# DLRM tower: reordered step plan, earlier dense split, and an on-chip path for the last chunk's Gram values

A Trainium2 kernel in raw Bass, reviewed for correctness before it was run.

## The reference

~~~python
import numpy as np
import jax
import jax.numpy as jnp
def _softmax(x, axis=-1):
    return jax.nn.softmax(x, axis=axis)
def _gelu(x):
    return jax.nn.gelu(x, approximate=True)
def _silu(x):
    return jax.nn.silu(x)
def _sigmoid(x):
    return jax.nn.sigmoid(x)
def _layernorm(x, axis=-1, eps=1e-05):
    m = jnp.mean(x, axis=axis, keepdims=True)
    v = jnp.var(x, axis=axis, keepdims=True)
    return (x - m) / jnp.sqrt(v + eps)
def _scatter_add(tgt, idx, src, axis=0):
    return tgt.at[idx].add(src)
def _segment_sum(src, seg, n):
    return jax.ops.segment_sum(src, seg, n)
kernel_name = 'mk_dlrm_tower_d1_rec_r8_4ed4d6'
def setup_inputs(seed: int=0):
    np.random.seed(seed)
    _w = jnp.asarray
    def _rec_inputs():
        import jax
        import jax.numpy as jnp
        _tk = jax.random.key(seed)
        ids = jnp.stack([jax.random.randint(jax.random.fold_in(_tk, 200 + f), (2048,), 0, v, jnp.int32) for f, v in enumerate([12500, 1000, 1250, 1000, 1000, 1000, 1000, 12500, 12500, 125000, 1000, 1250, 1000, 12500, 1000, 1250, 1000, 1000, 12500, 12500, 1000, 12500, 12500, 1000, 1250, 1000])], axis=1)
        tbl_0 = 0.05 * jax.random.normal(jax.random.fold_in(_tk, 500 + 0), (12500, 128), jnp.float32)
        tbl_1 = 0.05 * jax.random.normal(jax.random.fold_in(_tk, 500 + 1), (1000, 128), jnp.float32)
        tbl_2 = 0.05 * jax.random.normal(jax.random.fold_in(_tk, 500 + 2), (1250, 128), jnp.float32)
        tbl_3 = 0.05 * jax.random.normal(jax.random.fold_in(_tk, 500 + 3), (1000, 128), jnp.float32)
        tbl_4 = 0.05 * jax.random.normal(jax.random.fold_in(_tk, 500 + 4), (1000, 128), jnp.float32)
        tbl_5 = 0.05 * jax.random.normal(jax.random.fold_in(_tk, 500 + 5), (1000, 128), jnp.float32)
        tbl_6 = 0.05 * jax.random.normal(jax.random.fold_in(_tk, 500 + 6), (1000, 128), jnp.float32)
        tbl_7 = 0.05 * jax.random.normal(jax.random.fold_in(_tk, 500 + 7), (12500, 128), jnp.float32)
        tbl_8 = 0.05 * jax.random.normal(jax.random.fold_in(_tk, 500 + 8), (12500, 128), jnp.float32)
        tbl_9 = 0.05 * jax.random.normal(jax.random.fold_in(_tk, 500 + 9), (125000, 128), jnp.float32)
        tbl_10 = 0.05 * jax.random.normal(jax.random.fold_in(_tk, 500 + 10), (1000, 128), jnp.float32)
        tbl_11 = 0.05 * jax.random.normal(jax.random.fold_in(_tk, 500 + 11), (1250, 128), jnp.float32)
        tbl_12 = 0.05 * jax.random.normal(jax.random.fold_in(_tk, 500 + 12), (1000, 128), jnp.float32)
        tbl_13 = 0.05 * jax.random.normal(jax.random.fold_in(_tk, 500 + 13), (12500, 128), jnp.float32)
        tbl_14 = 0.05 * jax.random.normal(jax.random.fold_in(_tk, 500 + 14), (1000, 128), jnp.float32)
        tbl_15 = 0.05 * jax.random.normal(jax.random.fold_in(_tk, 500 + 15), (1250, 128), jnp.float32)
        tbl_16 = 0.05 * jax.random.normal(jax.random.fold_in(_tk, 500 + 16), (1000, 128), jnp.float32)
        tbl_17 = 0.05 * jax.random.normal(jax.random.fold_in(_tk, 500 + 17), (1000, 128), jnp.float32)
        tbl_18 = 0.05 * jax.random.normal(jax.random.fold_in(_tk, 500 + 18), (12500, 128), jnp.float32)
        tbl_19 = 0.05 * jax.random.normal(jax.random.fold_in(_tk, 500 + 19), (12500, 128), jnp.float32)
        tbl_20 = 0.05 * jax.random.normal(jax.random.fold_in(_tk, 500 + 20), (1000, 128), jnp.float32)
        tbl_21 = 0.05 * jax.random.normal(jax.random.fold_in(_tk, 500 + 21), (12500, 128), jnp.float32)
        tbl_22 = 0.05 * jax.random.normal(jax.random.fold_in(_tk, 500 + 22), (12500, 128), jnp.float32)
        tbl_23 = 0.05 * jax.random.normal(jax.random.fold_in(_tk, 500 + 23), (1000, 128), jnp.float32)
        tbl_24 = 0.05 * jax.random.normal(jax.random.fold_in(_tk, 500 + 24), (1250, 128), jnp.float32)
        tbl_25 = 0.05 * jax.random.normal(jax.random.fold_in(_tk, 500 + 25), (1000, 128), jnp.float32)
        _rk = jax.random.fold_in(_tk, 7)
        r_dense_features = -0.000520686 + 1.00062 * jax.random.normal(jax.random.fold_in(_rk, 101), (2048, 128), jnp.float32)
        W_top1 = 0.0405887 * jax.random.normal(jax.random.fold_in(_tk, 801), (607, 512), jnp.float32)
        W_top2 = 0.0441942 * jax.random.normal(jax.random.fold_in(_tk, 802), (512, 256), jnp.float32)
        W_top3 = 0.0625 * jax.random.normal(jax.random.fold_in(_tk, 803), (256, 1), jnp.float32)
        b_top1 = jnp.zeros((512,), jnp.float32)
        b_top2 = jnp.zeros((256,), jnp.float32)
        return (r_dense_features, ids, tbl_0, tbl_1, tbl_2, tbl_3, tbl_4, tbl_5, tbl_6, tbl_7, tbl_8, tbl_9, tbl_10, tbl_11, tbl_12, tbl_13, tbl_14, tbl_15, tbl_16, tbl_17, tbl_18, tbl_19, tbl_20, tbl_21, tbl_22, tbl_23, tbl_24, tbl_25, W_top1, b_top1, W_top2, b_top2, W_top3)
    r_dense_features, ids, tbl_0, tbl_1, tbl_2, tbl_3, tbl_4, tbl_5, tbl_6, tbl_7, tbl_8, tbl_9, tbl_10, tbl_11, tbl_12, tbl_13, tbl_14, tbl_15, tbl_16, tbl_17, tbl_18, tbl_19, tbl_20, tbl_21, tbl_22, tbl_23, tbl_24, tbl_25, W_top1, b_top1, W_top2, b_top2, W_top3 = _rec_inputs()
    def _L0_rec_setup():
        import jax, jax.numpy as jnp
        import numpy as np
        B, F, D = (2048, 26, 128)
        key = jax.random.key(seed)
        k1, k2 = jax.random.split(key)
        dense_features = jax.random.normal(k1, (B, D), dtype=jnp.float32)
        sparse_values = jax.random.normal(k2, (B, F, D), dtype=jnp.float32)
        return {'dense_features': dense_features, 'sparse_values': sparse_values}
    _L0_rec_all = _L0_rec_setup()
    _L0_rec_in = {k: v for k, v in _L0_rec_all.items() if k in ()}
    del _L0_rec_all
    return {'r_dense_features': r_dense_features, 'ids': ids, 'tbl_0': tbl_0, 'tbl_1': tbl_1, 'tbl_2': tbl_2, 'tbl_3': tbl_3, 'tbl_4': tbl_4, 'tbl_5': tbl_5, 'tbl_6': tbl_6, 'tbl_7': tbl_7, 'tbl_8': tbl_8, 'tbl_9': tbl_9, 'tbl_10': tbl_10, 'tbl_11': tbl_11, 'tbl_12': tbl_12, 'tbl_13': tbl_13, 'tbl_14': tbl_14, 'tbl_15': tbl_15, 'tbl_16': tbl_16, 'tbl_17': tbl_17, 'tbl_18': tbl_18, 'tbl_19': tbl_19, 'tbl_20': tbl_20, 'tbl_21': tbl_21, 'tbl_22': tbl_22, 'tbl_23': tbl_23, 'tbl_24': tbl_24, 'tbl_25': tbl_25, 'W_top1': W_top1, 'b_top1': b_top1, 'W_top2': W_top2, 'b_top2': b_top2, 'W_top3': W_top3}
def reference(r_dense_features, ids, tbl_0, tbl_1, tbl_2, tbl_3, tbl_4, tbl_5, tbl_6, tbl_7, tbl_8, tbl_9, tbl_10, tbl_11, tbl_12, tbl_13, tbl_14, tbl_15, tbl_16, tbl_17, tbl_18, tbl_19, tbl_20, tbl_21, tbl_22, tbl_23, tbl_24, tbl_25, W_top1, b_top1, W_top2, b_top2, W_top3):
    import jax
    import jax.numpy as jnp
    def _L0_rec_ref(dense_features, sparse_values):
        import jax, jax.numpy as jnp
        import numpy as np
        B, F, D = (2048, 26, 128)
        sd = jnp.einsum('bfd,bd->bf', sparse_values, dense_features)
        ss = jnp.einsum('bfd,bgd->bfg', sparse_values, sparse_values)
        iu, ju = jnp.triu_indices(F, k=1)
        pairs = ss[:, iu, ju]
        return jnp.concatenate([dense_features, sd, pairs], axis=1)
    e = jnp.stack([tbl_0[ids[:, 0]], tbl_1[ids[:, 1]], tbl_2[ids[:, 2]], tbl_3[ids[:, 3]], tbl_4[ids[:, 4]], tbl_5[ids[:, 5]], tbl_6[ids[:, 6]], tbl_7[ids[:, 7]], tbl_8[ids[:, 8]], tbl_9[ids[:, 9]], tbl_10[ids[:, 10]], tbl_11[ids[:, 11]], tbl_12[ids[:, 12]], tbl_13[ids[:, 13]], tbl_14[ids[:, 14]], tbl_15[ids[:, 15]], tbl_16[ids[:, 16]], tbl_17[ids[:, 17]], tbl_18[ids[:, 18]], tbl_19[ids[:, 19]], tbl_20[ids[:, 20]], tbl_21[ids[:, 21]], tbl_22[ids[:, 22]], tbl_23[ids[:, 23]], tbl_24[ids[:, 24]], tbl_25[ids[:, 25]]], axis=1)
    z = _L0_rec_ref(r_dense_features, e)
    z = z.reshape(z.shape[0], -1)
    h = jnp.concatenate([z, r_dense_features], axis=1)
    h = jnp.maximum(h @ W_top1 + b_top1, 0.0)
    h = jnp.maximum(h @ W_top2 + b_top2, 0.0)
    y = h @ W_top3
    return y
_drawn_inputs = setup_inputs
def setup_inputs(seed=0):
    import zlib
    import numpy as np
    out = dict(_drawn_inputs(seed))
    spreads = {'b_top1': (0.0, 0.1), 'b_top2': (0.0, 0.1)}
    factors = {}
    for name, (base, spread) in spreads.items():
        noise = np.random.default_rng([zlib.crc32(name.encode()), seed]).standard_normal(out[name].shape)
        drawn = base * np.exp(spread * noise) if base else spread * noise
        out[name] = jnp.asarray(drawn.astype(out[name].dtype))
    for name, factor in factors.items():
        out[name] = (out[name] * factor).astype(out[name].dtype)
    return out
~~~

## The kernel before

This version passed the check below.

~~~python
from contextlib import ExitStack
from itertools import accumulate
import concourse.bass as bass
from concourse import mybir
B, F, D = 2048, 26, 128
H1, H2 = 512, 256
NPAIR = F * (F - 1) // 2
ONE_HOT = (1, 3, 4, 5, 6, 10, 12, 14, 16)
ROWS = 1000
GATHERED = tuple(f for f in range(F) if f not in ONE_HOT)
NO, NG = len(ONE_HOT), len(GATHERED)
COLUMNS = GATHERED + ONE_HOT
CH = 256
NCH = B // CH
TILES = CH // 128
GROUPS = CH // 4
FW = F + 1
KT = 8
KP = ROWS // KT
SPLIT = KP // 16 * 16
TILE_W = 128 * FW
ET_TILES = 3
PHASE = (
    "O4 Z0 Z1 G4 G5 G6 G7 X0 Z2 W0 T0 O5 K0 T1 D0 D1 O6 K1 D2 D3 T2 D4 D5 O7 K2 T3 D6 D7 D8 O8 T4 M0 G0 "
    "G1 G2 G3 T5 O0 T6 Y0 O1 T7 O2 T8 O3 T9").split()
LAST = (
    "O4 Z0 Z1 G4 G5 G6 G7 X0 Z2 W0 T0 O5 K0 T1 D0 D1 O6 K1 D2 D3 T2 D4 D5 O7 K2 T3 D6 D7 D8 O8 T4 M0 G0 "
    "G1 G2 G3 T5 T6 Y0 T7 T8 T9").split()
TAIL = (
    "Z0 Z1 Z2 G4 G5 G6 G7 W0 X0 D0 D1 D2 D3 D4 D5 D6 D7 D8 K0 K1 K2 M0 Y0").split()
END = (
    "X0 Z0 K0 Z1 K1 Z2 K2 M0 Y0").split()
AHEAD = 4
LAST_WRITES, LAST_READS = ("SSAA", "SASASASAS")
G_STEPS = 8
def later(kind, n):
    if kind == "O" and n < AHEAD:
        return 1
    if kind in "ZXKMY":
        return -2
    return -1 if kind in "WDZXKMYy" or kind == "G" and n >= G_STEPS // 2 else 0
PLAN = [(step[0].upper(), p + later(step[0], int(step[1:])), int(step[1:])) for p in range(-1, NCH + 2)
        for step in (PHASE if p < NCH - 1 else LAST if p < NCH else TAIL if p == NCH else END)
        if 0 <= p + later(step[0], int(step[1:])) < NCH]
SIZES = (4, 4, 3, 3, 3)
FIELD_AT = list(accumulate(SIZES, initial=0))
TR_TABLES = max(SIZES)
TR_HALF = len(SIZES)
TR_SLOTS = TILES * TR_HALF
PAIRS = (NO + 1) // 2
G_BANKS = 4
G_GROUPS = GROUPS // G_BANKS
ID_RING = 2
OH_RING = 14
ROW_RING = 6
STAGES = 6
def ends_pair(n):
    return n % 2 == 1 or n == NO - 1
STARTED = [x for x in PLAN if x[0] == "T" or x[0] == "O" and x[2] % 2 == 0]
SLOT = {x: i for i, x in enumerate(STARTED)}
EMPTIED = {(kind, c, n - n % 2 if kind == "O" else n): i for i, (kind, c, n) in enumerate(
    x for x in PLAN if x[0] == "T" or x[0] == "O" and ends_pair(x[2]))}
BLOCKS = ((6, 4, 0, 0), (14, 4, 0, 80), (10, 4, 1, 0), (0, 2, 1, 64), (22, 2, 1, 116), (24, 2, 1, 124),
          (2, 2, 2, 0), (4, 2, 2, 48), (18, 4, 2, 92))
KZ = 3
ZW = KZ * 128
W_READY = 1 + 2 * (KZ + 2)
BIAS_ROW = ZW - 1
QUARTERS = 4
ET_BANKS = 4
LANDED = [16 * sum(block[2] == part for block in BLOCKS) for part in range(KZ)]
def z_inputs():
    rows = [-1] * ZW
    for i0, n, part, at in BLOCKS:
        for j in range(i0 + 1, FW):
            for i in range(i0, i0 + n):
                r = part * 128 + at + (j - i0 - 1) * n + i - i0
                if j == F:
                    rows[r] = D + COLUMNS[i]
                elif j > i:
                    a, b = sorted((COLUMNS[i], COLUMNS[j]))
                    rows[r] = D + F + a * (F - 1) - a * (a - 1) // 2 + b - a - 1
    return rows
def rows_use(c, n):
    i = c * TR_SLOTS + n
    landed = sum(16 * SIZES[j % TR_HALF] for j in range(i % ROW_RING, i + 1, ROW_RING))
    return i % ROW_RING, landed
def wait(eng, sem, value):
    if value > 0:
        eng.wait_ge(sem, value)
def dlrm_tower(nc, dense_t, ids_gather, ids_one_hot, tables, w1_dense, w1_z, w2, b2, w3, out):
    f32, f32r, i32 = mybir.dt.float32, mybir.dt.float32r, mybir.dt.int32
    ALU, ACT = mybir.AluOpType, mybir.ActivationFunctionType
    ctx = ExitStack()
    with ctx:
        def sb(name, shape, dt=f32):
            return ctx.enter_context(nc.sbuf_tensor(name, shape, dt))
        def banks(name, n):
            return [ctx.enter_context(nc.psum_tensor(f"{name}{i}", [128, 512], f32)) for i in range(n)]
        def sem(name):
            return ctx.enter_context(nc.semaphore(name))
        ident = sb("ident", [128, 128])
        first_row = sb("first_row", [128, 1])
        table_hi = sb("table_hi", [128, NO, KT, D], f32r)
        table_lo = sb("table_lo", [128, NO, KT, D], f32r)
        idx = sb("idx", [128, NCH * TILES * NG], i32)
        rows = sb("rows", [128, ROW_RING, TR_TABLES, D])
        idb = sb("idb", [128, ID_RING, 2, CH], i32)
        one_hot = sb("one_hot", [128, OH_RING, CH], f32r)
        xt = [sb(f"xt{i}", [128, CH]) for i in range(2)]
        et = sb("et", [128, ET_TILES * TILE_W])
        gram = sb("gram", [128, GROUPS * F])
        zt_raw = sb("zt_raw", [128, KZ, CH])
        x_parts = [sb(f"x_{part}", [128, CH], f32r) for part in ("hi", "lo")]
        zt_parts = [sb(f"zt_{part}", [128, KZ, CH], f32r) for part in ("hi", "lo")]
        h1_parts = [sb(f"h1_{part}", [128, H1 // 128, CH], f32r) for part in ("hi", "lo")]
        h2 = sb("h2", [128, H2 // 128, CH])
        y = h2[0:1, 0, :]
        spare = et[:, (ET_TILES - 1) * TILE_W:]
        raw = sb("raw", [128, 2560])
        W = KT * D
        staging = [spare[:, i * W:(i + 1) * W] for i in range(3)] + [raw[:, 0:W], raw[:, W:2 * W], gram[:, 0:W]]
        table = [staging[n % STAGES].rearrange("p (k d) -> p k d", k=KT) for n in range(NO)]
        flat_h2, flat_z = [t[:, :, :].rearrange("p a b -> p (a b)") for t in (h2, zt_raw)]
        w1_raw = [flat_h2, flat_z[:, 0:H1], raw[:, 0:H1], raw[:, H1:2 * H1]]
        w1_again = raw[:, 2 * H1:3 * H1]
        w2_raw = raw[:, 3 * H1:5 * H1]
        w1_parts = [sb(f"w1_{part}", [128, 1 + KZ, H1], f32r) for part in ("hi", "lo")]
        w2_parts = [sb(f"w2_{part}", [128, H1 // 128, H2], f32r) for part in ("hi", "lo")]
        w3s = sb("w3s", [128, H2 // 128])
        b2s = sb("b2s", [128, H2 // 128])
        gram_rows = nc.dram_tensor("gram_rows", (F, F, QUARTERS, GROUPS), f32).ap()
        et_ps = banks("et_ps", ET_BANKS)
        g_ps = banks("g_ps", 2)
        m_ps = banks("m_ps", 2)
        idx_in = [sem(f"idx_in{i}") for i in range(2)]
        idb_in = [sem(f"idb_in{i}") for i in range(ID_RING)]
        table_in = [sem(f"table_in{n}") for n in range(NO)]
        xt_in = [sem(f"xt_in{i}") for i in range(2)]
        w_in = [sem(f"w_in{i}") for i in range(KZ + 3)]
        consts = sem("consts")
        table_hi_done = sem("table_hi_done")
        table_lo_done = sem("table_lo_done")
        w_ready = sem("w_ready")
        one_set = sem("one_set")
        z_in = [sem(f"z_in{n}") for n in range(KZ)]
        written = sem("written")
        g_cleared = sem("g_cleared")
        rows_in = [sem(f"rows_in{j}") for j in range(ROW_RING)]
        oh_ready = sem("oh_ready")
        oh_used = sem("oh_used")
        t_done = sem("t_done")
        et_copied = sem("et_copied")
        xt_copied = sem("xt_copied")
        g_done = sem("g_done")
        g_copied = sem("g_copied")
        zt_hi_done = sem("zt_hi_done")
        zt_split = sem("zt_split")
        x_hi_done = sem("x_hi_done")
        x_split = sem("x_split")
        h1_sums = sem("h1_sums")
        h1_hi_done = sem("h1_hi_done")
        h1_split = sem("h1_split")
        h2_sums = sem("h2_sums")
        h2_done = sem("h2_done")
        y_sums = sem("y_sums")
        y_copied = sem("y_copied")
        y_out = sem("y_out")
        waits_apart = sem("waits_apart")
        block = ctx.enter_context(nc.Block())
        def apart(eng):
            eng.sem_inc(waits_apart, 1)
        def et_tile(tile):
            return et[:, tile % ET_TILES * TILE_W:(tile % ET_TILES + 1) * TILE_W]
        def et_fields(tile, f, n):
            return et_tile(tile).rearrange("d (b f) -> d f b", f=FW)[:, f:f + n, :]
        def write_gram(eng, c, name):
            writes = [q for q in range(QUARTERS) if name == (LAST_WRITES[q] if c == NCH - 1 else "S")]
            if writes:
                eng.wait_ge(g_copied, (c + 1) * G_BANKS)
                for part in range(KZ):
                    wait(eng, z_in[part], c * LANDED[part])
            for q in writes:
                src = gram[32 * q + 1:32 * q + FW, :].rearrange("j (i g) -> j i g", i=F)
                eng.dma_start(gram_rows[:, :, q, :], src).then_inc(written, 16)
        def read_block(eng, c, n, name):
            i0, width, part, at = BLOCKS[n]
            if name == (LAST_READS[n] if c == NCH - 1 else "S"):
                eng.wait_ge(written, (c + 1) * 16 * QUARTERS)
                wait(eng, zt_split, c * KZ)
                if part == KZ - 1:
                    eng.wait_ge(one_set, 1)
                src = gram_rows[i0:F, i0:i0 + width].rearrange("j i q g -> j i (q g)")
                eng.dma_start(zt_raw[at:at + width * (F - i0), part, :], src).then_inc(z_in[part], 16)
        @block.sync
        def _(sp):
            def load_ids(pair):
                c, i = divmod(pair, PAIRS)
                before, half = divmod(pair - ID_RING, PAIRS)
                wait(sp, oh_ready, (before * NO + min(2 * half + 2, NO)) * KT)
                n = min(2, NO - 2 * i)
                src = ids_one_hot[c:c + 1, 2 * i:2 * i + n, :]
                sp.dma_start(idb[:, pair % ID_RING, 0:n, :], src.broadcast_to([128, n, CH]))\
                    .then_inc(idb_in[pair % ID_RING], 16)
            def load_dense(c):
                wait(sp, xt_copied, c - 1)
                wait(sp, x_split, c - 1)
                sp.dma_start(xt[c % 2][:, :], dense_t[:, c * CH:(c + 1) * CH]).then_inc(xt_in[c % 2], 16)
            first = TILES * NG
            sp.dma_start(idx[:, 0:first], ids_gather[:, 0:first]).then_inc(idx_in[0], 16)
            load_ids(0)
            for n, f in enumerate(ONE_HOT):
                if n >= STAGES:
                    sp.wait_ge(table_lo_done, n - STAGES + 1)
                src = tables[f].rearrange("(p k) d -> p k d", k=KT)
                sp.dma_start(table[n][0:SPLIT], src[0:SPLIT]).then_inc(table_in[n], 16)
                sp.dma_start(table[n][SPLIT:KP], src[SPLIT:KP]).then_inc(table_in[n], 16)
                if n == 1:
                    load_ids(1)
                if n == 4:
                    load_dense(0)
                if n in (5, 7, NO - 1):
                    load_ids({5: 2, 7: 3}.get(n, PAIRS - 1))
            loaded = PAIRS
            sp.dma_start(idx[:, first:], ids_gather[:, first:]).then_inc(idx_in[1], 16)
            load_dense(1)
            sp.wait_ge(table_lo_done, 5)
            sp.dma_start(w1_raw[0], w1_dense[0:D, :]).then_inc(w_in[0], 16)
            sp.dma_start(w1_again, w1_dense[D:, :]).then_inc(w_in[0], 16)
            for k in range(KZ):
                sp.dma_start(w1_raw[1 + k], w1_z[k * 128:(k + 1) * 128, :]).then_inc(w_in[1 + k], 16)
            sp.dma_start(w2_raw.rearrange("p (k n) -> p k n", n=H2), w2.rearrange("(k p) n -> p k n", p=128))\
                .then_inc(w_in[KZ + 1], 16)
            sp.dma_start(b2s[:, :], b2).then_inc(w_in[KZ + 2], 16)
            sp.dma_start(w3s[:, :], w3).then_inc(w_in[KZ + 2], 16)
            for kind, c, n in PLAN:
                if kind == "O" and ends_pair(n):
                    pair = c * PAIRS + n // 2 + ID_RING
                    if loaded <= pair < NCH * PAIRS:
                        load_ids(pair)
                        if pair % PAIRS == 0 and pair // PAIRS >= 2:
                            load_dense(pair // PAIRS)
                if kind == "W":
                    write_gram(sp, c, "S")
                if kind == "D":
                    read_block(sp, c, n, "S")
        @block.gpsimd
        def _(pool):
            nc.gpsimd.memset(ident[:, :], 0.0).then_inc(consts, 1)
            nc.gpsimd.iota(first_row[:, :], [[0, 1]], base=0, channel_multiplier=KT,
                           allow_small_or_imprecise_dtypes=True).then_inc(consts, 1)
            pool.wait_ge(consts, 2)
            nc.gpsimd.affine_select(out=ident[:, :], in_=ident[:, :], compare_op=ALU.not_equal, fill=1.0,
                                    base=0, pattern=[[-1, 128]], channel_multiplier=1).then_inc(consts, 1)
            pool.wait_ge(idx_in[0], 16)
            for i in range(NCH * TR_SLOTS):
                if i == TR_SLOTS:
                    pool.wait_ge(idx_in[1], 16)
                wait(pool, t_done, i - ROW_RING + 1)
                apart(pool)
                tile, j = divmod(i, TR_HALF)
                for n in range(SIZES[j]):
                    k = FIELD_AT[j] + n
                    nc.gpsimd.indirect_dma_start(
                        out=rows[:, i % ROW_RING, n, :], out_offset=None, in_=tables[GATHERED[k]],
                        in_offset=bass.IndirectOffsetOnAxis(idx[:, tile * NG + k:tile * NG + k + 1], 0))\
                        .then_inc(rows_in[i % ROW_RING], 16)
        @block.scalar
        def _(act):
            def table_hi_part(n):
                act.wait_ge(table_in[n], 32)
                nc.scalar.copy(table_hi[0:KP, n], table[n][0:KP]).then_inc(table_hi_done, 1)
            for n in range(STAGES):
                table_hi_part(n)
            for kind, c, n in PLAN:
                if kind == "O" and n == 0:
                    wait(act, g_done, (c - 1) * G_BANKS + G_BANKS // 2)
                    if c == 1:
                        act.wait_ge(table_lo_done, NO)
                    act.wait_ge(xt_in[c % 2], (c // 2 + 1) * 16)
                    for t in range(TILES):
                        last = nc.scalar.copy(et_fields(TILES * c + t, F, 1)[:, 0, :].rearrange("d (q g) -> d q g", q=4),
                                              xt[c % 2][:, :].rearrange("d (q t g) -> d t q g", q=4, t=TILES)[:, t])
                    last.then_inc(xt_copied, 1)
                if kind == "O" and ends_pair(n):
                    act.wait_ge(oh_used, (c * NO + n + 1) * KT)
                    held = n % 2 + 1
                    src = et_ps[SLOT["O", c, n - n % 2] % ET_BANKS][:, 0:held * CH]\
                        .rearrange("d (f t b) -> d t f b", f=held, t=TILES)
                    for t in range(TILES):
                        last = nc.scalar.copy(et_fields(TILES * c + t, NG + n - n % 2, held), src[:, t])
                    last.then_inc(et_copied, 1)
                if kind == "O" and c == 0 and n + STAGES < NO:
                    table_hi_part(n + STAGES)
                if kind == "T":
                    act.wait_ge(t_done, c * TR_SLOTS + n + 1)
                    tile, j = divmod(c * TR_SLOTS + n, TR_HALF)
                    src = et_ps[SLOT["T", c, n] % ET_BANKS][:, 0:SIZES[j] * 128]
                    nc.scalar.copy(et_fields(tile, FIELD_AT[j], SIZES[j]),
                                   src.rearrange("d (f b) -> d f b", f=SIZES[j])).then_inc(et_copied, 1)
                if kind == "G" and n % 2 == 1:
                    bank = n // 2
                    act.wait_ge(g_done, c * G_BANKS + bank + 1)
                    if c == 0 and n == 1:
                        act.wait_ge(table_lo_done, NO)
                    if c > 0 and n == 1:
                        act.wait_ge(written, c * 16 * QUARTERS)
                    dst = gram[:, :].rearrange("p (f g) -> p g f", f=F)[:, bank * G_GROUPS:(bank + 1) * G_GROUPS, :]
                    src = g_ps[bank % 2][:, 0:G_GROUPS * F].rearrange("p (g f) -> p g f", f=F)
                    nc.scalar.copy(dst, src).then_inc(g_copied, 1)
                if kind == "W":
                    write_gram(act, c, "A")
                if kind == "D":
                    read_block(act, c, n, "A")
                if kind == "Z":
                    act.wait_ge(z_in[n], (c + 1) * LANDED[n])
                    if c == 0:
                        act.wait_ge(w_ready, W_READY)
                    wait(act, h1_sums, 2 * c)
                    nc.scalar.copy(zt_parts[0][:, n, :], zt_raw[:, n, :]).then_inc(zt_hi_done, 1)
                if kind == "K" and n == KZ - 1:
                    if c == 0:
                        act.wait_ge(w_ready, W_READY)
                        act.wait_ge(w_in[KZ + 2], 32)
                    wait(act, h2_sums, c)
                    for half in range(2):
                        act.wait_ge(h1_sums, 2 * c + half + 1)
                        nc.scalar.activation(h1_parts[0][:, 2 * half:2 * half + 2, :],
                                             m_ps[half][:, :].rearrange("p (m b) -> p m b", m=2), ACT.Relu)\
                            .then_inc(h1_hi_done, 1)
                if kind == "M":
                    act.wait_ge(h2_sums, c + 1)
                    wait(act, y_out, c * 16)
                    for m in range(2):
                        last = nc.scalar.activation(h2[:, m, :], m_ps[0][:, m * CH:(m + 1) * CH], ACT.Relu,
                                                    bias=b2s[:, m:m + 1])
                    last.then_inc(h2_done, 1)
                if kind == "Y":
                    act.wait_ge(y_sums, c + 1)
                    nc.scalar.copy(y, m_ps[1][0:1, 0:CH]).then_inc(y_copied, 1)
                    act.wait_ge(y_copied, c + 1)
                    act.dma_start(out[:, c * CH:(c + 1) * CH], y).then_inc(y_out, 16)
            act.wait_ge(y_out, NCH * 16)
        @block.vector
        def _(dve):
            for bank in g_ps:
                nc.vector.memset(bank[:, 0:G_GROUPS * F], 0.0).then_inc(g_cleared, 1)
            def split_parts(parts, src, hi_done, count, done):
                hi, lo = parts
                nc.vector.tensor_copy(hi, src).then_inc(hi_done, 1)
                dve.wait_ge(hi_done, count)
                nc.vector.tensor_tensor(lo, src, hi.bitcast(f32), ALU.subtract).then_inc(done, 1)
            def table_lo_part(n):
                dve.wait_ge(table_hi_done, n + 1)
                nc.vector.tensor_tensor(table_lo[0:KP, n], table[n][0:KP], table_hi[0:KP, n].bitcast(f32),
                                        ALU.subtract).then_inc(table_lo_done, 1)
            def build(unit):
                c, n = divmod(unit, NO)
                pair = c * PAIRS + n // 2
                if n % 2 == 0:
                    dve.wait_ge(idb_in[pair % ID_RING], (pair // ID_RING + 1) * 16)
                for k in range(KT):
                    at = unit * KT + k
                    wait(dve, oh_used, at - OH_RING + 1)
                    nc.vector.tensor_scalar(one_hot[0:KP, at % OH_RING, :], idb[0:KP, pair % ID_RING, n % 2, :],
                                            first_row[0:KP, 0:1], float(k), ALU.subtract, ALU.is_equal)\
                        .then_inc(oh_ready, 1)
                if unit + 1 < NO:
                    table_lo_part(unit + 1)
            def split_x(c):
                wait(dve, h1_sums, 2 * c)
                dve.wait_ge(xt_in[c % 2], (c // 2 + 1) * 16)
                split_parts([t[:, :] for t in x_parts], xt[c % 2][:, :], x_hi_done, c + 1, x_split)
            def split_weights(k):
                if k == 0:
                    dve.wait_ge(w_in[0], 32)
                    nc.vector.tensor_tensor(w1_raw[0], w1_raw[0], w1_again, ALU.add).then_inc(w_ready, 1)
                    dve.wait_ge(w_ready, 1)
                else:
                    dve.wait_ge(w_in[k], 16)
                if k <= KZ:
                    split_parts([t[:, k, :] for t in w1_parts], w1_raw[k], w_ready, 2 * k + 2, w_ready)
                else:
                    split_parts([t[:, :, :] for t in w2_parts], w2_raw.rearrange("p (k n) -> p k n", n=H2),
                                w_ready, 2 * k + 2, w_ready)
            nc.vector.memset(zt_raw[96:128, KZ - 1, :], 1.0).then_inc(one_set, 1)
            dve.wait_ge(consts, 3)
            table_lo_part(0)
            build(0)
            for kind, c, n in PLAN:
                if kind == "O" and c * NO + n + 1 < NCH * NO:
                    build(c * NO + n + 1)
                    if c == 1 and n < KZ + 2:
                        split_weights(n)
                if kind == "G" and c == 0 and n == G_STEPS - 1:
                    split_x(0)
                if kind == "Z":
                    dve.wait_ge(zt_hi_done, c * KZ + n + 1)
                    nc.vector.tensor_tensor(zt_parts[1][:, n, :], zt_raw[:, n, :], zt_parts[0][:, n, :].bitcast(f32),
                                            ALU.subtract).then_inc(zt_split, 1)
                if kind == "K" and n == KZ - 1:
                    for half in range(2):
                        dve.wait_ge(h1_hi_done, 2 * c + half + 1)
                        hi, lo = [t[:, 2 * half:2 * half + 2, :] for t in h1_parts]
                        nc.vector.scalar_tensor_tensor(lo, m_ps[half][:, :].rearrange("p (m b) -> p m b", m=2), 0.0,
                                                       hi.bitcast(f32), ALU.max, ALU.subtract).then_inc(h1_split, 1)
                    if c + 1 < NCH:
                        split_x(c + 1)
        @block.tensor
        def _(pe):
            pe.wait_ge(consts, 3)
            def first_layer(c, k):
                for m in range(4):
                    for a, b in ((0, 0), (1, 0), (0, 1)):
                        rhs = zt_parts[b][:, k - 1, :] if k else x_parts[b][:, :]
                        last = nc.tensor.matmul(m_ps[m // 2][:, m % 2 * CH:(m % 2 + 1) * CH],
                                                w1_parts[a][:, k, m * 128:(m + 1) * 128], rhs,
                                                start=k == m % 2 == 0 and (a, b) == (0, 0),
                                                stop=k == KZ and m % 2 == 1 and (a, b) == (0, 1))
                    if k == KZ and m % 2 == 1:
                        last.then_inc(h1_sums, 1)
            for kind, c, n in PLAN:
                if (kind == "T" or kind == "O" and n % 2 == 0) and SLOT[kind, c, n] >= ET_BANKS:
                    pe.wait_ge(et_copied, EMPTIED[STARTED[SLOT[kind, c, n] - ET_BANKS]] + 1)
                if kind == "T":
                    place, landed = rows_use(c, n)
                    ps = et_ps[SLOT["T", c, n] % ET_BANKS]
                    pe.wait_ge(rows_in[place], landed)
                    for k in range(SIZES[n % TR_HALF]):
                        last = nc.tensor.transpose(ps[:, k * 128:(k + 1) * 128], rows[:, place, k, :], ident[:, :])
                    last.then_inc(t_done, 1)
                if kind == "O":
                    ps = et_ps[SLOT["O", c, n - n % 2] % ET_BANKS]
                    for k in range(KT):
                        at = (c * NO + n) * KT + k
                        pe.wait_ge(oh_ready, at + 1)
                        for part in (table_hi, table_lo):
                            last = nc.tensor.matmul(ps[:, n % 2 * CH:(n % 2 + 1) * CH], part[0:KP, n, k, :],
                                                    one_hot[0:KP, at % OH_RING, :], start=k == 0 and part is table_hi,
                                                    stop=k == KT - 1 and part is table_lo)
                        last.then_inc(oh_used, 1)
                if kind == "G":
                    bank = n // 2
                    if c == 0 and n == 0:
                        pe.wait_ge(g_cleared, 2)
                    if n % (G_STEPS // 2) == 0:
                        slot = (n // (G_STEPS // 2) + 1) * TR_HALF - 1
                        pe.wait_ge(et_copied, max(EMPTIED["T", c, slot], EMPTIED["O", c, (NO - 1) // 2 * 2]) + 1)
                        pe.wait_ge(xt_copied, c + 1)
                    if n % 2 == 0:
                        wait(pe, g_copied, c * G_BANKS + bank - 1)
                    e = et_tile(TILES * c + n // (G_STEPS // 2))
                    for i in range(GROUPS // G_STEPS):
                        grp = n * GROUPS // G_STEPS + i
                        for q in range(4):
                            at, col = (32 * q + grp % 32) * FW, grp % G_GROUPS * F
                            last = nc.tensor.matmul(g_ps[bank % 2][32 * q:32 * q + FW, col:col + F], e[:, at:at + FW],
                                                    e[:, at:at + F], start=True, stop=True)
                    if n % 2 == 1:
                        last.then_inc(g_done, 1)
                if kind == "X":
                    if c == 0:
                        pe.wait_ge(w_ready, W_READY)
                    pe.wait_ge(x_split, c + 1)
                    wait(pe, h1_split, 2 * c)
                    wait(pe, y_copied, c)
                    first_layer(c, 0)
                if kind == "K":
                    pe.wait_ge(zt_split, c * KZ + n + 1)
                    first_layer(c, n + 1)
                if kind == "M":
                    for m in range(2):
                        for k in range(4):
                            if m == 0 and k == 0:
                                pe.wait_ge(h1_split, 2 * c + 1)
                            if m == 0 and k == 2:
                                pe.wait_ge(h1_split, 2 * c + 2)
                            for a, b in ((0, 0), (1, 0), (0, 1)):
                                last = nc.tensor.matmul(m_ps[0][:, m * CH:(m + 1) * CH],
                                                        w2_parts[a][:, k, m * 128:(m + 1) * 128],
                                                        h1_parts[b][:, k, :],
                                                        start=k == 0 and (a, b) == (0, 0),
                                                        stop=k == 3 and (a, b) == (0, 1))
                    last.then_inc(h2_sums, 1)
                if kind == "Y":
                    pe.wait_ge(h2_done, c + 1)
                    for k in range(H2 // 128):
                        last = nc.tensor.matmul(m_ps[1][0:1, 0:CH], w3s[:, k:k + 1], h2[:, k, :],
                                                start=k == 0, stop=k == H2 // 128 - 1)
                    last.then_inc(y_sums, 1)
def kernel(**inputs):
    import numpy as np
    import concourse.bacc as bacc
    from concourse.bass_utils import run_bass_kernel_spmd
    nc = bacc.Bacc("TRN2", target_bir_lowering=False, num_devices=1)
    arrays = {}
    def give(name, a):
        a = np.ascontiguousarray(a)
        arrays[name] = a
        return nc.dram_tensor(name, a.shape, mybir.dt.from_np(a.dtype), kind="ExternalInput").ap()
    ids = np.asarray(inputs["ids"])
    gather = ids[:, list(GATHERED)].reshape(NCH, QUARTERS, TILES, 32, NG).transpose(1, 3, 0, 2, 4)\
        .reshape(128, NCH * TILES * NG)
    one_hot = ids[:, list(ONE_HOT)].reshape(NCH, QUARTERS, TILES, 32, NO).transpose(0, 4, 2, 1, 3).reshape(NCH, NO, CH)
    w1 = np.asarray(inputs["W_top1"])
    z_rows = np.array(z_inputs())
    w1_z = np.zeros((ZW, H1), w1.dtype)
    w1_z[z_rows >= 0] = w1[z_rows[z_rows >= 0]]
    w1_z[BIAS_ROW] = np.asarray(inputs["b_top1"])
    args = [
        give("dense_t", np.asarray(inputs["r_dense_features"]).T),
        give("ids_gather", gather),
        give("ids_one_hot", one_hot),
        [give(f"tbl_{f}_in", np.asarray(inputs[f"tbl_{f}"])) for f in range(F)],
        give("w1_dense", np.concatenate([w1[:D], w1[D + F + NPAIR:]])),
        give("w1_z", w1_z),
        give("w2", np.asarray(inputs["W_top2"])),
        give("b2", np.asarray(inputs["b_top2"]).reshape(H2 // 128, 128).T),
        give("w3", np.asarray(inputs["W_top3"]).reshape(H2 // 128, 128).T),
    ]
    out = nc.dram_tensor("out", (1, B), mybir.dt.float32, kind="ExternalOutput").ap()
    dlrm_tower(nc, *args, out)
    r = run_bass_kernel_spmd(nc, [arrays], core_ids=[0])
    return r.results[0]["out"].reshape(B, 1)
~~~

## The change

The change shortens the end of the pipeline. The last chunk's pair products no longer go through DRAM: TensorE transposes the columns of `gram`, ScalarE and VectorE pack them into row order in a free embedding tile (`turned`), and TensorE transposes them back into PSUM, where the hi/lo split reads them. The plan also spreads the Gram steps between other work, finishes chunk 6 inside the last full phase, and drops the END phase. The dense split for the next chunk is released by a new `x_used` count, so it no longer waits for the whole first layer.

~~~diff
--- before.py
+++ after.py
@@ -20,28 +20,25 @@
 SPLIT = KP // 16 * 16
 TILE_W = 128 * FW
 ET_TILES = 3
 PHASE = (
-    "O4 Z0 Z1 G4 G5 G6 G7 X0 Z2 W0 T0 O5 K0 T1 D0 D1 O6 K1 D2 D3 T2 D4 D5 O7 K2 T3 D6 D7 D8 O8 T4 M0 G0 "
-    "G1 G2 G3 T5 O0 T6 Y0 O1 T7 O2 T8 O3 T9").split()
+    "O4 Z0 Z1 G4 X0 G5 T0 O5 G6 Z2 K0 T1 G7 W0 O6 K1 T2 O7 D0 D1 D2 T3 D3 D4 D5 O8 T4 D6 D7 D8 K2 G0 O0 "
+    "G1 M0 G2 T5 Y0 G3 T6 O1 T7 O2 T8 O3 T9").split()
 LAST = (
-    "O4 Z0 Z1 G4 G5 G6 G7 X0 Z2 W0 T0 O5 K0 T1 D0 D1 O6 K1 D2 D3 T2 D4 D5 O7 K2 T3 D6 D7 D8 O8 T4 M0 G0 "
-    "G1 G2 G3 T5 T6 Y0 T7 T8 T9").split()
+    "O4 Z0 Z1 G4 X0 G5 T0 O5 G6 Z2 K0 T1 G7 W0 O6 K1 T2 O7 D0 D1 D2 T3 D3 D4 D5 O8 T4 D6 D7 D8 K2 G0 T5 "
+    "G1 M0 G2 T6 Y0 G3 z0 z1 x0 k0 T7 z2 k1 k2 T8 m0 y0 T9").split()
 TAIL = (
-    "Z0 Z1 Z2 G4 G5 G6 G7 W0 X0 D0 D1 D2 D3 D4 D5 D6 D7 D8 K0 K1 K2 M0 Y0").split()
-END = (
-    "X0 Z0 K0 Z1 K1 Z2 K2 M0 Y0").split()
+    "G4 G5 x0 G6 G7 A0 A1 A2 A3 V0 A4 A5 z0 V1 A6 V2 z1 k0 z2 k1 k2 m0 y0").split()
 AHEAD = 4
-LAST_WRITES, LAST_READS = ("SSAA", "SASASASAS")
 G_STEPS = 8
 def later(kind, n):
     if kind == "O" and n < AHEAD:
         return 1
     if kind in "ZXKMY":
         return -2
-    return -1 if kind in "WDZXKMYy" or kind == "G" and n >= G_STEPS // 2 else 0
-PLAN = [(step[0].upper(), p + later(step[0], int(step[1:])), int(step[1:])) for p in range(-1, NCH + 2)
-        for step in (PHASE if p < NCH - 1 else LAST if p < NCH else TAIL if p == NCH else END)
+    return -1 if kind in "WDAVZXKMYzxkmy" or kind == "G" and n >= G_STEPS // 2 else 0
+PLAN = [(step[0].upper(), p + later(step[0], int(step[1:])), int(step[1:])) for p in range(-1, NCH + 1)
+        for step in (PHASE if p < NCH - 1 else LAST if p < NCH else TAIL)
         if 0 <= p + later(step[0], int(step[1:])) < NCH]
 SIZES = (4, 4, 3, 3, 3)
 FIELD_AT = list(accumulate(SIZES, initial=0))
 TR_TABLES = max(SIZES)
@@ -65,11 +62,16 @@
 KZ = 3
 ZW = KZ * 128
 W_READY = 1 + 2 * (KZ + 2)
 BIAS_ROW = ZW - 1
+BLOCKS_END = ZW - 4
 QUARTERS = 4
 ET_BANKS = 4
 LANDED = [16 * sum(block[2] == part for block in BLOCKS) for part in range(KZ)]
+LAST_GROUPS = (((6, 7, 8, 9), (0,), "A"), ((14, 15, 16, 17), (1,), "V"), ((10, 11, 12, 13), (2,), "A"),
+               ((0, 1, 22, 23), (3, 4), "V"), ((24, 25, 2, 3), (5, 6), "V"), ((4, 5), (7,), "A"),
+               ((18, 19, 20, 21), (8,), "V"))
+LAST_OF_PART = (1, 4, 6)
 def z_inputs():
     rows = [-1] * ZW
     for i0, n, part, at in BLOCKS:
         for j in range(i0 + 1, FW):
@@ -143,8 +145,13 @@
         table_lo_done = sem("table_lo_done")
         w_ready = sem("w_ready")
         one_set = sem("one_set")
         z_in = [sem(f"z_in{n}") for n in range(KZ)]
+        a_done = sem("a_done")
+        a_copied_act = sem("a_copied_act")
+        a_copied_dve = sem("a_copied_dve")
+        ones_turned = sem("ones_turned")
+        v_done = sem("v_done")
         written = sem("written")
         g_cleared = sem("g_cleared")
         rows_in = [sem(f"rows_in{j}") for j in range(ROW_RING)]
         oh_ready = sem("oh_ready")
@@ -157,8 +164,9 @@
         zt_hi_done = sem("zt_hi_done")
         zt_split = sem("zt_split")
         x_hi_done = sem("x_hi_done")
         x_split = sem("x_split")
+        x_used = sem("x_used")
         h1_sums = sem("h1_sums")
         h1_hi_done = sem("h1_hi_done")
         h1_split = sem("h1_split")
         h2_sums = sem("h2_sums")
@@ -173,26 +181,41 @@
         def et_tile(tile):
             return et[:, tile % ET_TILES * TILE_W:(tile % ET_TILES + 1) * TILE_W]
         def et_fields(tile, f, n):
             return et_tile(tile).rearrange("d (b f) -> d f b", f=FW)[:, f:f + n, :]
-        def write_gram(eng, c, name):
-            writes = [q for q in range(QUARTERS) if name == (LAST_WRITES[q] if c == NCH - 1 else "S")]
-            if writes:
-                eng.wait_ge(g_copied, (c + 1) * G_BANKS)
-                for part in range(KZ):
-                    wait(eng, z_in[part], c * LANDED[part])
-            for q in writes:
+        def write_gram(eng, c):
+            eng.wait_ge(g_copied, (c + 1) * G_BANKS)
+            for part in range(KZ):
+                wait(eng, z_in[part], c * LANDED[part])
+            for q in range(QUARTERS):
                 src = gram[32 * q + 1:32 * q + FW, :].rearrange("j (i g) -> j i g", i=F)
                 eng.dma_start(gram_rows[:, :, q, :], src).then_inc(written, 16)
-        def read_block(eng, c, n, name):
+        def read_block(eng, c, n):
             i0, width, part, at = BLOCKS[n]
-            if name == (LAST_READS[n] if c == NCH - 1 else "S"):
-                eng.wait_ge(written, (c + 1) * 16 * QUARTERS)
-                wait(eng, zt_split, c * KZ)
-                if part == KZ - 1:
-                    eng.wait_ge(one_set, 1)
-                src = gram_rows[i0:F, i0:i0 + width].rearrange("j i q g -> j i (q g)")
-                eng.dma_start(zt_raw[at:at + width * (F - i0), part, :], src).then_inc(z_in[part], 16)
+            eng.wait_ge(written, (c + 1) * 16 * QUARTERS)
+            wait(eng, zt_split, c * KZ)
+            if part == KZ - 1:
+                eng.wait_ge(one_set, 1)
+            src = gram_rows[i0:F, i0:i0 + width].rearrange("j i q g -> j i (q g)")
+            eng.dma_start(zt_raw[at:at + width * (F - i0), part, :], src).then_inc(z_in[part], 16)
+        turned = et_tile(TILES * NCH - 3)[0:GROUPS, 0:QUARTERS * ZW].rearrange("g (q r) -> g q r", q=QUARTERS)
+        def last_z(part):
+            return (g_ps + et_ps[ET_BANKS - 1:])[part][:, 0:CH]
+        def a_copies(name, n):
+            return sum(who == name for _, _, who in LAST_GROUPS[:n + 1])
+        def await_turned(eng, n):
+            wait(eng, a_copied_act, a_copies("A", n))
+            wait(eng, a_copied_dve, a_copies("V", n))
+        def copy_group(copy, n, done):
+            columns, blocks, _ = LAST_GROUPS[n]
+            for block in blocks:
+                i0, width, part, at = BLOCKS[block]
+                src = et_ps[n % ET_BANKS][0:GROUPS, columns.index(i0) * 128:(columns.index(i0) + width) * 128]\
+                    .rearrange("g (i q j) -> g q j i", i=width, q=QUARTERS)[:, :, i0 + 1:FW, :]
+                rows_at = part * 128 + at
+                last = copy(turned[:, :, rows_at:rows_at + width * (F - i0)]
+                            .rearrange("g q (j i) -> g q j i", i=width), src)
+            last.then_inc(done, 1)
         @block.sync
         def _(sp):
             def load_ids(pair):
                 c, i = divmod(pair, PAIRS)
@@ -237,14 +260,14 @@
                 if kind == "O" and ends_pair(n):
                     pair = c * PAIRS + n // 2 + ID_RING
                     if loaded <= pair < NCH * PAIRS:
                         load_ids(pair)
-                        if pair % PAIRS == 0 and pair // PAIRS >= 2:
-                            load_dense(pair // PAIRS)
+                if kind == "O" and n == 6 and 1 <= c < NCH - 1:
+                    load_dense(c + 1)
                 if kind == "W":
-                    write_gram(sp, c, "S")
+                    write_gram(sp, c)
                 if kind == "D":
-                    read_block(sp, c, n, "S")
+                    read_block(sp, c, n)
         @block.gpsimd
         def _(pool):
             nc.gpsimd.memset(ident[:, :], 0.0).then_inc(consts, 1)
             nc.gpsimd.iota(first_row[:, :], [[0, 1]], base=0, channel_multiplier=KT,
@@ -272,9 +295,9 @@
                 nc.scalar.copy(table_hi[0:KP, n], table[n][0:KP]).then_inc(table_hi_done, 1)
             for n in range(STAGES):
                 table_hi_part(n)
             for kind, c, n in PLAN:
-                if kind == "O" and n == 0:
+                if kind == "O" and n == 1:
                     wait(act, g_done, (c - 1) * G_BANKS + G_BANKS // 2)
                     if c == 1:
                         act.wait_ge(table_lo_done, NO)
                     act.wait_ge(xt_in[c % 2], (c // 2 + 1) * 16)
@@ -307,18 +330,21 @@
                         act.wait_ge(written, c * 16 * QUARTERS)
                     dst = gram[:, :].rearrange("p (f g) -> p g f", f=F)[:, bank * G_GROUPS:(bank + 1) * G_GROUPS, :]
                     src = g_ps[bank % 2][:, 0:G_GROUPS * F].rearrange("p (g f) -> p g f", f=F)
                     nc.scalar.copy(dst, src).then_inc(g_copied, 1)
-                if kind == "W":
-                    write_gram(act, c, "A")
-                if kind == "D":
-                    read_block(act, c, n, "A")
+                if kind == "A" and LAST_GROUPS[n][2] == "A":
+                    act.wait_ge(a_done, n + 1)
+                    copy_group(nc.scalar.copy, n, a_copied_act)
                 if kind == "Z":
-                    act.wait_ge(z_in[n], (c + 1) * LANDED[n])
+                    if c == NCH - 1:
+                        act.wait_ge(v_done, n + 1)
+                    else:
+                        act.wait_ge(z_in[n], (c + 1) * LANDED[n])
                     if c == 0:
                         act.wait_ge(w_ready, W_READY)
                     wait(act, h1_sums, 2 * c)
-                    nc.scalar.copy(zt_parts[0][:, n, :], zt_raw[:, n, :]).then_inc(zt_hi_done, 1)
+                    src = last_z(n) if c == NCH - 1 else zt_raw[:, n, :]
+                    nc.scalar.copy(zt_parts[0][:, n, :], src).then_inc(zt_hi_done, 1)
                 if kind == "K" and n == KZ - 1:
                     if c == 0:
                         act.wait_ge(w_ready, W_READY)
                         act.wait_ge(w_in[KZ + 2], 32)
@@ -367,9 +393,9 @@
                         .then_inc(oh_ready, 1)
                 if unit + 1 < NO:
                     table_lo_part(unit + 1)
             def split_x(c):
-                wait(dve, h1_sums, 2 * c)
+                wait(dve, x_used, c)
                 dve.wait_ge(xt_in[c % 2], (c // 2 + 1) * 16)
                 split_parts([t[:, :] for t in x_parts], xt[c % 2][:, :], x_hi_done, c + 1, x_split)
             def split_weights(k):
                 if k == 0:
@@ -393,20 +419,27 @@
                     if c == 1 and n < KZ + 2:
                         split_weights(n)
                 if kind == "G" and c == 0 and n == G_STEPS - 1:
                     split_x(0)
+                if kind == "K" and n == 0 and c + 1 < NCH:
+                    split_x(c + 1)
                 if kind == "Z":
                     dve.wait_ge(zt_hi_done, c * KZ + n + 1)
-                    nc.vector.tensor_tensor(zt_parts[1][:, n, :], zt_raw[:, n, :], zt_parts[0][:, n, :].bitcast(f32),
+                    src = last_z(n) if c == NCH - 1 else zt_raw[:, n, :]
+                    nc.vector.tensor_tensor(zt_parts[1][:, n, :], src, zt_parts[0][:, n, :].bitcast(f32),
                                             ALU.subtract).then_inc(zt_split, 1)
+                if kind == "A" and n == 0:
+                    dve.wait_ge(a_done, 1)
+                    nc.vector.memset(turned[:, :, BLOCKS_END:ZW], 1.0).then_inc(ones_turned, 1)
+                if kind == "A" and LAST_GROUPS[n][2] == "V":
+                    dve.wait_ge(a_done, n + 1)
+                    copy_group(nc.vector.tensor_copy, n, a_copied_dve)
                 if kind == "K" and n == KZ - 1:
                     for half in range(2):
                         dve.wait_ge(h1_hi_done, 2 * c + half + 1)
                         hi, lo = [t[:, 2 * half:2 * half + 2, :] for t in h1_parts]
                         nc.vector.scalar_tensor_tensor(lo, m_ps[half][:, :].rearrange("p (m b) -> p m b", m=2), 0.0,
                                                        hi.bitcast(f32), ALU.max, ALU.subtract).then_inc(h1_split, 1)
-                    if c + 1 < NCH:
-                        split_x(c + 1)
         @block.tensor
         def _(pe):
             pe.wait_ge(consts, 3)
             def first_layer(c, k):
@@ -418,8 +451,10 @@
                                                 start=k == m % 2 == 0 and (a, b) == (0, 0),
                                                 stop=k == KZ and m % 2 == 1 and (a, b) == (0, 1))
                     if k == KZ and m % 2 == 1:
                         last.then_inc(h1_sums, 1)
+                if k == 0:
+                    last.then_inc(x_used, 1)
             for kind, c, n in PLAN:
                 if (kind == "T" or kind == "O" and n % 2 == 0) and SLOT[kind, c, n] >= ET_BANKS:
                     pe.wait_ge(et_copied, EMPTIED[STARTED[SLOT[kind, c, n] - ET_BANKS]] + 1)
                 if kind == "T":
@@ -457,8 +492,24 @@
                             last = nc.tensor.matmul(g_ps[bank % 2][32 * q:32 * q + FW, col:col + F], e[:, at:at + FW],
                                                     e[:, at:at + F], start=True, stop=True)
                     if n % 2 == 1:
                         last.then_inc(g_done, 1)
+                if kind == "A":
+                    pe.wait_ge(g_copied, NCH * G_BANKS)
+                    if n >= ET_BANKS:
+                        await_turned(pe, n - ET_BANKS)
+                    for k, i in enumerate(LAST_GROUPS[n][0]):
+                        last = nc.tensor.transpose(et_ps[n % ET_BANKS][0:GROUPS, k * 128:(k + 1) * 128],
+                                                   gram[:, i * GROUPS:(i + 1) * GROUPS], ident[:, :])
+                    last.then_inc(a_done, 1)
+                if kind == "V":
+                    await_turned(pe, LAST_OF_PART[n])
+                    if n == KZ - 1:
+                        pe.wait_ge(ones_turned, 1)
+                    for q in range(QUARTERS):
+                        last = nc.tensor.transpose(last_z(n)[:, q * GROUPS:(q + 1) * GROUPS],
+                                                   turned[:, q, n * 128:(n + 1) * 128], ident[0:GROUPS, 0:GROUPS])
+                    last.then_inc(v_done, 1)
                 if kind == "X":
                     if c == 0:
                         pe.wait_ge(w_ready, W_READY)
                     pe.wait_ge(x_split, c + 1)
~~~

## The check

The check is the build for the chip, then a run in the instruction-level simulator with its race detector on. The run must end, and the outputs must be finite and agree with the reference within bounds. The ways it can end:

A. it passes
B. a data race: two accesses to the same memory (SBUF, PSUM or DRAM) that nothing orders, a PSUM bank conflict among them
C. a semaphore race: a wait that different increments can meet, or an increment or clear that is not ordered with a wait and can change what the wait sees
D. deadlock or hang: instructions wait on each other for ever, whether the build finds the cycle, the simulator stops, or the run times out
E. NaN or inf turns up in an output or on the way
F. wrong values: finite, but they differ from the reference by more than the check allows
G. a read of memory that was never written or still holds another tile's data, or an access out of bounds
H. the build refuses the kernel: no space, an operand or instruction that the hardware rules do not allow, or a check of the builder such as low-precision accumulation
I. the chip stops the program with an error

## The review, before the run

**Plan coverage.** With p from -1 to 8, Z/X/K/M/Y run for chunks 0–4 in PHASE, 5 and 6 in LAST, and 7 in TAIL. W and D run for chunks 0–6. A and V run only for chunk 7. G4–G7 of chunk 7 run in TAIL. No step is missing or doubled.

**et_ps ring.** Starts per phase are O4 T0 T1 O6 T2 T3 O8 T4 O0' T5 T6 T7 O2' T8 T9. Each start needs the slot four back to be emptied by an earlier step. T2 needs O4, emptied at O5. T4 needs O6, emptied at O7. O2' needs O0', emptied at O1'. T0 needs O2', emptied at O3'. All hold, and ACT copies in EMPTIED order.

**et tiles.** The dense copies moved to `n == 1`, the first ACT write into the next chunk's tiles. It waits for `(c - 1) * G_BANKS + G_BANKS // 2`, which PE signals at G3, and G3 precedes O1 in PHASE. For chunk 1 it still waits for `table_lo_done` at NO before touching the staging tile.

**xt and x_parts.** `load_dense(c+1)` at O6 of chunk c needs `xt_copied >= c` (O1 of chunk c-1) and `x_split >= c`. That split comes from K0 of chunk c-2, earlier in the same phase, or from G7 of chunk 0 when c = 1. `split_x(c+1)` waits for `x_used >= c+1`, and X0 precedes K0. At the end, `x_split` reaches 8 at k0 of chunk 6, before TAIL's x0. `xt_in[1]` reaches 64 from four loads.

**zt_raw as weight staging.** D of chunk 0 has no zt_split wait. It follows G7, and PE passed O4 of chunk 1 first. That needs unit 13, which VectorE builds after `split_weights(2)`. Safe.

**gram.** G1 of chunk c waits for `written >= c*64`. Chunk 7 needs 448, from chunks 0–6. A0 waits for `g_copied` 32, which also follows every ACT copy out of et_ps and g_ps. Gram partitions 27–31 of each quadrant hold the initial zeros, so the identity transposes meet no NaN.

**A and V banks.** A0–A6 use banks 0,1,2,3,0,1,2. A4 waits for act 1, A5 for dve 1, A6 for act 2; each covers the previous reader. V0 and V1 use g_ps. V2 uses bank 3 after act 3 and dve 4, which includes group 3. ACT and DVE never read one bank unordered, because the Z subtract follows `zt_hi_done`.

**TAIL deadlock.** DVE's z0 precedes A6 and needs ACT's z0, which needs v_done 1 and a_done 6. PE produces both without DVE's z0. V2 needs DVE's A6, while ACT's z1 needs only V1. No cycle.

**Layout.** `g (i q j) -> g q j i` sliced at i0+1:27, written as (j i), gives row (j-i0-1)*width + i-i0, as `z_inputs` has it. V writes columns q*64+g, matching `(q g)`. Parts 0 and 1 are full and part 2 fills 0–123. `BLOCKS_END` = 380 gives four rows of ones, three with zero weights and one bias row. V2 waits for `ones_turned`.

**Operands.** The copies have three free dimensions beside the partition. Only one Z input is in PSUM, within the Trainium skill's rule in "PSUM — Partial Sum Buffer". The fp32 identity transposes repeat the form T already uses. About six more semaphores fit easily.

**Least trust.** `turned` lies in tile 13's slot (slot 1), with ACT and DVE writing interleaved rows while PE reads others. Chunk 7 uses slots 2 and 0, and G4–G7 of chunk 6 precede a_done. The row ranges are disjoint: 0–79 against 80–127 in part 0, and groups 2–4 all precede V1. Only a detector that merged strided ranges would object.

A 0.87, B 0.04, C 0.02, D 0.02, E 0.005, F 0.015, G 0.01, H 0.015, I 0.005

Forecast: A

## The result

The version passed the check.

## An earlier try

An earlier version of this change failed with a data race:

~~~text
PsumBankConflict: PSUM bank conflict (core 0): PE WRITE(g_ps0) and the earlier Activation READ(g_ps0) both use PSUM bank 4, partitions 0-31, and nothing orders them: the earlier instruction is Activation instruction #284 and engine PE is only synchronized with Activation instructions through #282. Two engines may not access one 2048-byte PSUM bank within the same 32-partition quadrant at the same time, reads included and whether or not their bytes overlap (here partitions 0-127 on Activation and 0-127 on PE): the bank is one single-ported RAM per partition and the hardware does not arbitrate. On trn2 the NEFF runs to completion and NRT reports TRAINIUM_NC_ERROR_TYPE_PSUM_COLLISION (NRT_EXEC_COMPLETED_WITH_ERR, code 1004), a colliding read can return corrupted data and a colliding Activation or DVE write is mostly dropped; measured for every pairing of a PE write, an Activation read or write and a DVE read or write in one block, clean across quadrants and across banks. Order the two with a semaphore wait, or put them on different banks. (neuron-cc's scheduler fences such pairs, in a pass concourse does not run; Tile serializes the accesses to each PSUM bank.)
[cut]
~~~

From that version to this one:

~~~diff
--- before.py
+++ after.py
@@ -199,7 +199,7 @@
             eng.dma_start(zt_raw[at:at + width * (F - i0), part, :], src).then_inc(z_in[part], 16)
         turned = et_tile(TILES * NCH - 3)[0:GROUPS, 0:QUARTERS * ZW].rearrange("g (q r) -> g q r", q=QUARTERS)
         def last_z(part):
-            return g_ps[part // 2][:, part % 2 * CH:(part % 2 + 1) * CH]
+            return (g_ps + et_ps[ET_BANKS - 1:])[part][:, 0:CH]
         def a_copies(name, n):
             return sum(who == name for _, _, who in LAST_GROUPS[:n + 1])
         def await_turned(eng, n):
~~~

## Which parts matter

Each of these was run through the same check:

- the change without its part at lines 320 to 401 (from `nc.scalar.copy(zt_parts[0][:, n, :], zt_raw[:, n, :]).then_inc(zt_hi_d`) of the kernel before: deadlocked ("DeadlockException: Deadlock detected! / simulate(): machine quiescent with 40 timeline(s) still parked — deadlock: /   core 0 I-153: parked on SemWait { wait: SyncWait { sync_type: semaphore, id: 152, ant_name: Some("x_split"), wait_mode: sem_ge_imm, wait_value: Some(2), wait_reg: None }, receive_overhead_ns: 0 }")
- the change without its part at lines 407 to 461 (from `if c + 1 < NCH:`) of the kernel before: deadlocked ("DeadlockException: Deadlock detected! / simulate(): machine quiescent with 43 timeline(s) still parked — deadlock: /   core 0 I-153: parked on SemWait { wait: SyncWait { sync_type: semaphore, id: 152, ant_name: Some("x_split"), wait_mode: sem_ge_imm, wait_value: Some(2), wait_reg: None }, receive_overhead_ns: 0 }")

## Why

**The output banks of the V steps decide it.** The earlier try differs in one line, and the detector named `PE WRITE(g_ps0)` against an earlier Activation read of the same bank.

Its `last_z` was `g_ps[part // 2][:, part % 2 * CH:(part % 2 + 1) * CH]`, so parts 0 and 1 shared g_ps0 at disjoint columns. V0's write to g_ps0 is unchanged in the passing version. The PE write that the fix took off that bank is V1.

V1 waits only through `await_turned(pe, LAST_OF_PART[n])` with group 4. That is two ScalarE copies (groups 0 and 2) and three VectorE copies (groups 1, 3, 4). After its group 2 copy ScalarE issues the group 5 copy and then the Z0 copy from `last_z(0)`, so V1 is ordered behind neither. If waits are not numbered, #282, #283 and #284 are these three copies.

Now `(g_ps + et_ps[ET_BANKS - 1:])[part]` gives g_ps0, g_ps1 and et_ps3. V1 still does not wait for Z0, and need not. V2 takes et_ps3, which group 3 used. Its wait for group 6 is ScalarE 3 and VectorE 4, and VectorE's group 3 copy is its second.

**A banks.** A0 waits for `pe.wait_ge(g_copied, NCH * G_BANKS)`, 32. The last ScalarE copy counted there is G7 of chunk 7, which follows all the other ScalarE copies of the T, O and G steps out of et_ps and g_ps. A4, A5 and A6 reuse banks 0, 1 and 2 behind `await_turned(pe, n - ET_BANKS)`, which covers the group that had the bank.

**Tail progress.** VectorE runs A1, A3, A4, Z0, A6. Its Z0 waits for ScalarE's Z0, which needs V0 and, by program order, A5's transposes. PE reaches both with one VectorE copy. V2 then needs A6's copy, which follows VectorE's Z0.

**Dense split.** `wait(dve, x_used, c)` lets VectorE overwrite `x_parts` once PE's X of chunk c-1 is done, since `first_layer` increments after its k = 0 matmuls. Two left-out runs stopped on `x_split` at 2:

- Without lines 320 to 401, the call at K0 is missing and the old one after K2 is gone too. Only `split_x(0)` remains, so the count stays at 1.
- Without lines 407 to 461, PE never increments `x_used`. VectorE's K0 of chunk 0 calls `split_x(1)`, which waits for 1 for ever.

The waits for exactly 2 are SP's `load_dense(3)`, at O6 of chunk 2 (p = 2), and PE's X of chunk 1 (p = 3). Neither run is a cycle: the increment is absent. In the second run VectorE parks at K0 in p = 2, before it builds the one-hots for O7, so PE cannot reach p = 3 and the waiter is SP. For the first run the message does not say which.

The place of the call matters as well. `load_dense(c + 1)` at O6 needs `x_split` at c, which VectorE gives at K0 of chunk c-2 (for c = 1, at G7 of chunk 0), ahead of O6 in PHASE. Had the split stayed after K2, which now follows O8, SP would hold back the ids due at its O7 step. VectorE's build at O8 needs those ids, and its split comes later still: a cycle (not run).

**Layout.** `"g (i q j) -> g q j i"` sliced `i0 + 1:FW` gives row (j - i0 - 1) * width + i - i0, as in `z_inputs`. A wrong order here would give wrong values (not run).

**Not settled.** Both left-out runs stop before the tail, so they say nothing about the A and V steps. Only the pass and the earlier try cover those.

## On a chip

The pass shows that the orders exist and the simulated values agree; speed and the accuracy of the fp32r hi/lo products on silicon rest on nothing shown. For the bank fault of the earlier try, the Trainium skill's page "PSUM — Partial Sum Buffer" says a chip runs to completion with status 1004 and may return corrupted reads, so a plain look at the end of the run would not locate it.

## The review in hindsight

The forecast was right. The step that decided it is the paragraph on A and V banks, together with the `x_used` and `xt` counts, and both agree with the runs.

There is a real gap. The paragraph says "V0 and V1 use g_ps" and for those two banks argues only that ScalarE and VectorE do not collide with each other. It does not say that V0 and V1 land in different banks, g_ps0 and g_ps1, nor that V1's PE write would otherwise meet ScalarE's Z0 read. That distinction is what separates this version from the one that raced.

The deadlock argument, "PE produces both without DVE's z0", holds the clue. PE can run ahead of the Z reads, so each V output needs a bank no Z step is still reading. The least-trust place was named as `turned`; the earlier try shows that `last_z` deserved it.

## What to carry to other kernels

When PE writes several results that another engine reads later, list the PSUM bank of each and ask whether the next PE write waits for each reader of the previous one. Disjoint columns of one bank do not help; look for a separate bank or a semaphore wait, and check the bank's other users too. When a producer call moves and its release gets a new semaphore, check that the call, the increment and the wait all exist, and that the call comes in plan order before the steps that need it.
